# A change to a kernel

A Trainium2 kernel in raw Bass. Each change is traced through the code before it is run; then its result is given, and at the end why.

## The kernel

This version passes the check below. Parts that the changes do not touch are left out, as marked.

~~~python
from contextlib import ExitStack
import numpy as np
import concourse.bass as bass
from concourse import mybir
F32 = mybir.dt.float32
BF16 = mybir.dt.bfloat16
I32 = mybir.dt.int32
ALU = mybir.AluOpType
ACT = mybir.ActivationFunctionType
AX = mybir.AxisListType
P = 128
TOP = 0x40000000
# ... lines 13 to 18 left out
EPS = 1e-5
def bits_as_float(v):
    return float(np.array([v], np.uint32).view(np.float32)[0])
def gnn_ffn_kernel(nc, x, src, dst, etype, wf, wb, loop_w, fwd_bias, bwd_bias, self_bias,
                   wr, br, w1, b1, w2, b2, table_f, table_b, out):
    N, D = x.shape
    E = src.shape[0]
    R = wf.shape[0]
    H = w1.shape[1]
    NB = -(-N // P)
    LAST = N - (NB - 1) * P
    KC = D // P
    HC = H // P
    PAD_ROW = N * R
    EP = 125
    EC = E // EP
    PADS = P - 1
    PASSES = NB
# ... lines 37 to 42 stand in the diff
    PARTS = 21
# ... lines 44 to 49 stand in the diff
            return ctx.enter_context(nc.sbuf_tensor(name, shape, dt))
        def pb(name, shape, dt=F32):
            return ctx.enter_context(nc.psum_tensor(name, shape, dt))
        def sem(name):
            return ctx.enter_context(nc.semaphore(name))
        h_mem = sb("h_mem", [P, NB * D])
        h = h_mem[:, :].rearrange("p (b d) -> p b d", d=D)
        acc_mem = sb("acc_mem", [P, NB * (D + 1)])
        acc = acc_mem[:, :].rearrange("p (b c) -> p b c", c=D + 1)
        skeys = acc_mem[:, 0:2 * LANE].rearrange("p (a f) -> p a f", a=2)
        skeys_i = skeys.bitcast(I32)
        KEPT = NB - 3 * LANE // D
        held = h_mem[:, KEPT * D:NB * D].rearrange("p (a f) -> p a f", a=3)
        work = [acc_mem[:, (2 + a) * LANE:(3 + a) * LANE] for a in range(2)]
        work_i = [w.bitcast(I32) for w in work]
        typ_i = acc_mem[:, 4 * LANE:4 * LANE + EC].bitcast(I32)
        xt2 = acc_mem[:, 0:KC * NB * P].rearrange("p (c n) -> p c n", c=KC)
        w_mem = sb("w_mem", [P, KC * R * D])
        wrel = w_mem[:, :].rearrange("p (c r o) -> p c r o", c=KC, r=R)
        w1_sb = w_mem[:, 0:KC * H].rearrange("p (c m) -> p c m", c=KC)
        w2_sb = w_mem[:, KC * H:KC * H + HC * D].rearrange("p (c o) -> p c o", c=HC)
        g_mem = sb("g_mem", [P, HALF * (D + 1)])
        grow = g_mem[:, :].rearrange("p (s c) -> p s c", c=D + 1)
        hot_hi = g_mem[:, 0:HIST * 8].bitcast(BF16).rearrange("p (a c v) -> p a c v", a=2, v=8)
        oh_mem = sb("oh_mem", [P, 2 * HALF * P])
        onehot = oh_mem[:, :].rearrange("p (a s n) -> p a s n", a=2, s=HALF)
        hot_lo = oh_mem[:, 0:HIST * 8].bitcast(BF16).rearrange("p (a c v) -> p a c v", a=2, v=8)
        hid = oh_mem[:, 0:HC * 512].rearrange("p (c n) -> p c n", c=HC)
        stage = sb("stage", [P, 2, R * D // 2])
        keys = sb("keys", [P, PASSES * TILES + KEYS], I32)
        ends_i = [keys[:, a * EC:(a + 1) * EC] for a in range(2)]
        loop_sb = sb("loop_sb", [P, KC, D])
        ident = sb("ident", [P, P])
        iota_f = sb("iota_f", [P, P])
        xh = sb("xh", [P, 2, D])
        xts = sb("xts", [P, 2, KC, P])
        bias_bc = sb("bias_bc", [P, 4, D])
        iota_i = stage[:, 0, 448:576].bitcast(I32)
        one = stage[:, 0, 576:577]
        sgn3 = sb("sgn3", [P, 3, 8])
        small_i = sb("small_i", [P, 16], I32)
        sgn = sb("sgn", [P, 8])
        sgn2 = sb("sgn2", [P, 8])
        blkmask = xh[:, 0, 0:P]
# ... lines 94 to 98 left out
        padn = sb("padn", [P, 4])
        stats = stage[:, 1, 0:NB * 6].rearrange("p (b c) -> p b c", c=6)
        mv = sb("mv", [P, NB, 2])
        mneg = sb("mneg", [P, NB])
        rstd = sb("rstd", [P, NB])
        lt = sb("lt", [P, NB])
        rows_i = sb("rows_i", [P, 2, HALF + 3], I32)
        loc_i = sb("loc_i", [P, 2, HALF + 3], I32)
        loc_f = sb("loc_f", [P, 2, HALF + 3])
        pad_f = sb("pad_f", [P, 2, HALF + 3])
        blk_i = sb("blk_i", [1, 2, HALF + 3], I32)
        late_at = [0]
        def late(*shape):
            size = int(np.prod(shape))
            at = g_mem[:, late_at[0]:late_at[0] + size]
            late_at[0] += size
            return at if len(shape) == 1 else at.rearrange("p (a b) -> p a b", a=shape[0])
        inv = sb("inv", [P, NB])
        has = sb("has", [P, NB])
        wts = late(NB)
        key_i = late(2, NB).bitcast(I32)
        key_f = late(2, NB)
        cmp_f = stage[:, 0, 0:WAYS * NB].rearrange("p (w b) -> p w b", w=WAYS)
        cnt_f = late(2, WAYS)
        steps_f = late(WAYS + 1)
        thr = sb("thr", [P, 4])
        tie = late(4, NB)
        wr_sb = sb("wr_sb", [P, KC])
# ... lines 127 to 132 stand in the diff
        bank = [pb(f"bank{n}", [P, 512]) for n in range(8)]
        ring = bank[0:4]
        pj = bank[4:6]
# ... lines 136 to 146 stand in the diff
        gathered = [sem(f"gathered{n}") for n in range(HALF)]
        out_done = [sem("out_done0"), sem("out_done1")]
        block = ctx.enter_context(nc.Block())
        @block.sync
        def _(sp):
            for a in range(2):
                sp.sem_inc(stage_free[a], 1)
# ... lines 154 to 159 left out
            for c in range(KC):
                sp.dma_start(wrel[:, c], wf[:, c * P:(c + 1) * P, :].rearrange("r p o -> p r o")).then_inc(S["wf_in"], 16)
                sp.dma_start(loop_sb[:, c], loop_w[c * P:(c + 1) * P, :]).then_inc(S["loop_in"], 16)
                sp.dma_start(wr_sb[:, c:c + 1], wr[c * P:(c + 1) * P, :]).then_inc(S["bias_in"], 16)
            for n, b in enumerate((fwd_bias, bwd_bias, self_bias, b2)):
                sp.dma_start(bias_bc[:, n, :], b.rearrange("(a d) -> a d", a=1).broadcast_to([P, D])).then_inc(S["bias_in"], 16)
            sp.dma_start(b1_sb[:, :], b1.rearrange("(c p) -> p c", p=P), allow_slow_non_contiguous=True).then_inc(S["bias_in"], 16)
            sp.dma_start(br_sb[:, :], br.rearrange("(a d) -> a d", a=1).broadcast_to([P, 1])).then_inc(S["bias_in"], 16)
            def store_block(table, i, n):
                t = table.rearrange("(b p r) d -> b p (r d)", p=P, r=R)
                for a in range(2):
                    sp.wait_ge(S["proj_out"], n * PB + (a + 1) * (PB // 2) + 2)
                    sp.dma_start(t[bass.ds(i, 1), :, a * (R * D // 2):(a + 1) * (R * D // 2)].rearrange("a p f -> (a p) f"),
                                 stage[:, a, :]).then_inc(stored[a], 16)
                    sp.wait_ge(stored[a], (n + 1) * 16)
                    sp.sem_inc(stage_free[a], 1)
            with sp.Fori(0, NB) as i:
                store_block(table_f, i, i)
            sp.wait_ge(S["proj_done"], NB * PB)
# ... lines 179 to 187 left out
            sp.wait_ge(S["proj_done"], 2 * NB * PB)
            sp.dma_start(w1_sb, w1.rearrange("(c p) m -> p c m", p=P)).then_inc(S["ffn_in"], 16)
            sp.dma_start(w2_sb, w2.rearrange("(c p) o -> p c o", p=P)).then_inc(S["ffn_in"], 16)
            with sp.Fori(0, (NB - 1) // 2) as i:
                for a in range(2):
                    sp.wait_ge(S["fin_ready"], 2 * i + a + 2)
                    sp.dma_start(out[bass.ds(i * 2 * P + a * P, P), :], h[:, bass.ds(2 * i + a, 1), :].rearrange("p a d -> p (a d)")).then_inc(out_done[a], 16)
            sp.wait_ge(S["fin_ready"], NB + 1)
# ... lines 196 to 199 left out
        def _(pool):
            g = nc.gpsimd
            g.memset(h[:, NB - 1, :], 0.0).then_inc(S["const_ready"], 1)
            g.iota(iota_i[:, :], pattern=[[1, P]], base=0, channel_multiplier=0).then_inc(S["pool_const"], 1)
            g.iota(small_i[:, 0:8], pattern=[[0, 8]], base=0, channel_multiplier=1).then_inc(S["pool_const"], 1)
            g.iota(pad_i[:, :], pattern=[[1, P]], base=PAD_ROW, channel_multiplier=0).then_inc(S["pool_const"], 1)
            g.memset(ident[:, :], 0.0).then_inc(S["pool_const"], 1)
            g.memset(one, 1.0).then_inc(S["pool_const"], 1)
            pool.wait_ge(S["pool_const"], 5)
            g.affine_select(out=ident[:, :], in_=ident[:, :], compare_op=ALU.not_equal, fill=1.0,
                            base=0, pattern=[[-1, P]], channel_multiplier=1).then_inc(S["pool_const"], 1)
            for hot in (hot_hi, hot_lo):
                for a in range(2):
                    g.memset(hot[:, a, HIST - 6:HIST, :], 0.0).then_inc(S["pool_const"], 1)
            pool.wait_ge(S["hist_chunk"], 2 * (EC // (HIST - 6)))
            g.memset(grow[:, :, D:D + 1], 1.0).then_inc(S["pool_const"], 1)
            def gather(table, i):
                for t in range(TILES):
                    half, s = t // HALF, t % HALF
                    pool.wait_ge(S["mm_done"], TILES * i + t + 1)
                    if s == 0:
                        pool.wait_ge(S["half_ready"], 2 * i + half + 1)
                    pool.sem_inc(S["gather_go"], 1)
                    g.indirect_dma_start(grow[:, s, 0:D], None, table,
                                         bass.IndirectOffsetOnAxis(rows_i[:, half, s:s + 1], 0)).then_inc(gathered[s], 16)
            pool.wait_ge(S["pool_const"], 11)
            for a in range(2):
                pool.wait_ge(stored[a], NB * 16)
            with pool.Fori(0, PASSES) as i:
# ... lines 229 to 231 left out
            with pool.Fori(PASSES, 2 * PASSES) as i:
                gather(table_b, i)
            pool.wait_ge(S["mm_done"], 2 * PASSES * TILES + HALF)
            g.memset(ones[:, :], 1.0).then_inc(S["pool_const"], 1)
            pool.wait_ge(S["pool_const"], 12)
            g.affine_select(out=tri[:, :], in_=ones[:, :], compare_op=ALU.is_gt, fill=0.0,
                            base=0, pattern=[[1, P]], channel_multiplier=-1).then_inc(S["pool_const"], 1)
        @block.scalar
        def _(act):
            a_ = nc.scalar
# ... lines 242 to 249 stand in the diff
                a_.activation(xh[:, 0, :], h[:, bass.ds(i, 1), :].rearrange("p a d -> p (a d)"), ACT.Identity,
                              bias=mneg[:, bass.ds(i, 1)]).then_inc(S["xh_part"], 1)
                act.wait_ge(S["xh_part"], n + 1)
                a_.activation(xh[:, 1, :], xh[:, 0, :], ACT.Copy, scale=rstd[:, bass.ds(i, 1)]).then_inc(S["xh_ready"], 1)
            def copy_turned(n, odd):
                act.wait_ge(S["turned"], n + 2)
                a_.activation(xts[:, odd, :, :].rearrange("p c n -> p (c n)"), ps_t[:, odd * KC * P:(odd + 1) * KC * P],
                              ACT.Copy).then_inc(S["xt_ready"], 1)
            def one_hots(i, half):
                act.wait_ge(S["half_ready"], 2 * i + half + 1)
                for s in range(HALF):
                    a_.activation(onehot[:, half, s, :], iota_f[:, :], ACT.Abs, bias=loc_f[:, half, s:s + 1]).then_inc(S["hot_parts"], 1)
                act.wait_ge(S["hot_parts"], (2 * i + half + 1) * HALF)
                both = onehot[:, half, :, :].rearrange("p s n -> p (s n)")
                a_.activation(both, both, ACT.Relu, scale=-1.0, bias=1.0).then_inc(S["onehots_ready"], 1)
            def project_out(n, following, odd, i=None):
                if following is not None:
                    norm_block(following, n + 1)
                for k in range(PB):
                    half, at = k // (PB // 2), k % (PB // 2) * 512
                    if k == TURN_AT and following is not None:
                        copy_turned(n + 1, 1 - odd)
                    act.wait_ge(S["proj_done"], n * PB + k + 1)
                    if at == 0:
                        act.wait_ge(stage_free[half], n + 1)
                    a_.activation(stage[:, half, at:at + 512], pj[k % 2][:, :], ACT.Copy).then_inc(S["proj_out"], 1)
# ... lines 276 to 279 left out
            def project_pairs(start, stop, base):
                with act.Fori(start // 2, stop // 2) as j:
                    for a in range(2):
                        project_out(2 * j + a + base, 2 * j + a + 1, (a + base) % 2, 2 * j + a if base else None)
            act.wait_ge(S["pad_counts"], 2)
            norm_block(0, 0)
# ... lines 286 to 288 left out
            for half in range(2):
                one_hots(0, half)
            project_pairs(0, SPLIT, NB)
            act.wait_ge(S["x_in"], 64)
            project_pairs(SPLIT, NB - 1, NB)
            project_out(2 * NB - 1, None, (2 * NB - 1) % 2, NB - 1)
# ... lines 295 to 325 stand in the diff
                    links[0] += 1
                    x_.then_inc(S["dve_chain"], 1)
                dve.wait_ge(S["dve_chain"], links[0])
            dve.wait_ge(S["pool_const"], 10)
            link(v.memset(skeys[:, :, :], bits_as_float(SENTINEL)),
# ... lines 331 to 352 stand in the diff
            link(v.tensor_tensor(sgn2[:, 1:7], sgn[:, 0:6], sgn[:, 1:7], ALU.mult))
            link(v.tensor_scalar(hist_s[:, :].bitcast(I32), iota_i[:, :], 3, None, ALU.logical_shift_right),
                 v.tensor_scalar(small_i[:, 8:9], small_i[:, 0:1], 3, None, ALU.logical_shift_right),
                 v.tensor_scalar(small_i[:, 9:10], small_i[:, 0:1], 7, None, ALU.bitwise_and),
                 v.tensor_scalar(hist_c[:, :].bitcast(I32), iota_i[:, 0:64], 7, None, ALU.bitwise_and))
            link(v.tensor_copy(padn[:, 0:2], small_i[:, 8:10]),
                 v.tensor_copy(iota_f[:, :], hist_s[:, :].bitcast(I32)),
                 v.tensor_copy(sel_lo, hist_c[:, :].bitcast(I32)))
            link(v.tensor_scalar(blkmask, iota_f[:, :], padn[:, 0:1], None, ALU.is_equal),
                 v.tensor_scalar(sel_hi, iota_f[:, 0:64], padn[:, 1:2], None, ALU.is_equal),
                 v.tensor_scalar(sel_lo, sel_lo, padn[:, 1:2], None, ALU.is_equal))
            link(v.tensor_copy(iota_f[:, :], iota_i[:, :]))
            dve.wait_ge(S["edges_in"], 48)
            W = HIST - 6
            for d in range(2):
                node = ends_i[d][0:EP, :]
                link(v.tensor_scalar(work_i[0][0:EP, 0:EC], node, 10, None, ALU.logical_shift_right),
                     v.tensor_scalar(work_i[1][0:EP, 0:EC], node, 7, 7, ALU.logical_shift_right, ALU.bitwise_and))
                for c in range(EC // W):
                    n = d * (EC // W) + c
                    if n >= 2:
                        dve.wait_ge(S["hist_chunk"], n - 1)
                    for digit, hot in ((0, hot_hi), (1, hot_lo)):
                        v.tensor_tensor(hot[0:EP, n % 2, 0:W, :],
                                        work_i[digit][0:EP, c * W:(c + 1) * W].unsqueeze(2).broadcast_to([EP, W, 8]),
                                        iota_f[0:EP, 0:8].unsqueeze(1).broadcast_to([EP, W, 8]),
                                        ALU.is_equal).then_inc(S["hot_ready"], 1)
                dve.wait_ge(S["hot_ready"], 2 * (d + 1) * (EC // W))
            for d in range(2):
                dve.wait_ge(S["hist_chunk"], 2 * (EC // W))
                v.tensor_tensor(hist_s[:, :], bank[d][:, 0:P], blkmask, ALU.mult).then_inc(S["hist_masked"], 1)
                dve.wait_ge(S["hist_sum"], d + 1)
                v.tensor_tensor(hist_c[:, :], bank[2][:, 0:64], sel_lo, ALU.mult).then_inc(S["hist_picked"], 1)
                dve.wait_ge(S["hist_total"], d + 1)
# ... lines 387 to 400 left out
            v.tensor_copy(padn[:, 2:3], iota_f[:, 0:1]).then_inc(S["pad_counts"], 2)
# ... lines 402 to 413 left out
            def put(ins):
                nonlocal count
                count += 1
                ins.then_inc(done, 1)
# ... lines 418 to 462 left out
            def only_from(c, least, step):
# ... lines 464 to 469 left out
                with dve.Else():
                    if now[2] % 2 != was[2] % 2:
                        v.tensor_copy(now[0], was[0]).then_inc(done, now[1] - was[1])
                    else:
                        dve.sem_inc(done, now[1] - was[1])
            def merge_half(c, part, half, lanes):
                nonlocal cur, count
                plain = part in range(8, 15) or part > 15
                if plain:
# ... lines 479 to 486 left out
                    if part == 20 and half == 1:
                        ready()
                        dve.sem_clear(done)
# ... lines 490 to 502 left out
            with dve.Fori(0, 2) as d:
# ... lines 504 to 512 left out
                dve.sem_clear(done)
# ... lines 514 to 518 left out
            dve.wait_ge(S["turned"], NB + 2)
            link(v.tensor_copy(held[:, 0, :], skeys[:, 1, :]))
            def copy_keys(d, q, source):
                dve.wait_ge(S["keys_out"], 4 * d + q + 1)
                to = keys[:, d * PASSES * TILES:d * PASSES * TILES + KEYS].rearrange("p (r c) -> p c r", c=16)
                v.tensor_copy(to[:, 4 * q:4 * q + 4, :],
                              source[:, :].bitcast(I32).rearrange("p (c r) -> p c r", c=4)[:, :, 0:KEYS // 16]).then_inc(S["keys_copied"], 1)
# ... lines 526 to 529 left out
            dve.sem_inc(S["added"], 4)
            def stage_half(i, half, wait):
                kt = keys[:, bass.ds(i * TILES + half * HALF, HALF)]
                v.tensor_scalar(rows_i[:, half, 0:HALF], kt, (1 << ROW_BITS) - 1, None, ALU.bitwise_and).then_inc(S["cmp_ready"], 1)
                v.tensor_scalar(loc_i[:, half, 0:HALF], kt, ROW_BITS, P - 1, ALU.logical_shift_right, ALU.bitwise_and).then_inc(S["cmp_ready"], 1)
                v.tensor_scalar(blk_i[0:1, half, 0:HALF], kt[0:1, :], 24, 63,
                                ALU.logical_shift_right, ALU.bitwise_and).then_inc(S["cmp_ready"], 1)
                dve.wait_ge(S["cmp_ready"], wait + 3)
                v.tensor_scalar(pad_f[:, half, 0:HALF], rows_i[:, half, 0:HALF], float(PAD_ROW), -1000.0,
                                ALU.is_ge, ALU.mult).then_inc(S["cmp_ready"], 1)
                v.tensor_scalar(blk_i[0:1, half, 0:HALF], blk_i[0:1, half, 0:HALF], float(NB - 1), None, ALU.min).then_inc(S["cmp_ready"], 1)
                dve.wait_ge(S["cmp_ready"], wait + 5)
                v.tensor_tensor(loc_f[:, half, 0:HALF], pad_f[:, half, 0:HALF], loc_i[:, half, 0:HALF], ALU.subtract).then_inc(S["half_ready"], 1)
            for half in range(2):
                stage_half(0, half, 5 * half)
            def load_blocks(i, half):
                dve.wait_ge(S["half_ready"], 2 * i + half + 1)
                dve.sem_inc(S["blocks_go"], 1)
                _, blocks = nc.values_load_multi_w_load_instructions(
# ... lines 549 to 551 left out
            def add_tile(i, t, blk):
                dve.wait_ge(S["mm_done"], TILES * i + t + HALF + 1)
                dve.wait_ge(S["added"], TILES * i + t + 4)
                to = acc[:, bass.ds(blk, 1), :].rearrange("p a c -> p (a c)")
                v.tensor_tensor(to, ring[t % 4][:, 0:D + 1], to, ALU.add).then_inc(S["added"], 1)
            def add_tiles(i):
                for half in range(2):
                    blocks = load_blocks(i, half)
# ... lines 560 to 562 left out
            def self_loop(i):
                hb = h[:, bass.ds(i, 1), :].rearrange("p a d -> p (a d)")
                dve.wait_ge(S["self_done"], i + 1)
                v.scalar_tensor_tensor(out=hb, in0=ps_s[:, 0:D], scalar=2.0, in1=hb, op0=ALU.mult, op1=ALU.add).then_inc(S["h_ready"], 1)
                dve.wait_ge(S["h_ready"], 2 * i + 2)
                v.tensor_tensor(hb, hb, bias_bc[:, 2, :], ALU.add).then_inc(S["h_ready"], 1)
            dve.wait_ge(S["bias_in"], (KC + 6) * 16)
            bufs = [held[:, 1, :], held[:, 2, :]]
            with dve.Fori(0, 7) as c:
                for a in range(3):
                    i = 3 * c + a
                    for half in range(2):
                        blocks = load_blocks(i, half)
                        for s in range(HALF):
                            t = half * HALF + s
                            add_tile(i, t, blocks[s])
# ... lines 579 to 583 left out
            with dve.Fori(MERGED, SPLIT) as i:
                add_tiles(i)
                self_loop(i)
            for q in range(4):
                copy_keys(1, q, ps_t)
            dve.wait_ge(S["keys_copied"], 8)
            v.memset(h[:, NB - 1, :], 0.0).then_inc(S["held_free"], 1)
# ... lines 591 to 624 stand in the diff
            wt_i = wts[:, :].bitcast(I32)
            link(v.tensor_scalar(key_i[:, 0, :], wt_i, 31, None, ALU.arith_shift_right))
            link(v.tensor_scalar(key_i[:, 0, :], key_i[:, 0, :], -(1 << 31), None, ALU.bitwise_or))
            link(v.tensor_tensor(key_i[:, 0, :], key_i[:, 0, :], wt_i, ALU.bitwise_xor))
            link(v.tensor_scalar(key_i[:, 1, :], key_i[:, 0, :], 0xFFFF, None, ALU.bitwise_and))
            link(v.tensor_scalar(key_i[:, 0, :], key_i[:, 0, :], 16, 0xFFFF, ALU.logical_shift_right, ALU.bitwise_and))
            link(v.tensor_copy(key_f[:, :, :], key_i[:, :, :]))
            link(v.tensor_scalar(key_f[:, 0, NB - 1:NB], key_f[:, 0, NB - 1:NB], 1.0, None, ALU.add))
            link(v.tensor_scalar(thr[:, 2:3], small_i[:, 0:1], float(LAST), None, ALU.is_lt))
            link(v.tensor_scalar(key_f[:, 0, NB - 1:NB], key_f[:, 0, NB - 1:NB], thr[:, 2:3], -1.0, ALU.mult, ALU.add))
            link(v.tensor_scalar(steps_f[:, 0:WAYS], iota_f[:, 1:WAYS + 1], 1.0, None, ALU.mult))
            rounds = 0
            for phase in range(2):
                if phase == 1:
                    link(v.tensor_scalar(tie[:, 0, :], key_f[:, 0, :], thr[:, 0:1], None, ALU.is_equal),
                         v.tensor_scalar(tie[:, 1, :], key_f[:, 0, :], thr[:, 0:1], 65537.0, ALU.is_gt, ALU.mult),
                         v.tensor_scalar(tie[:, 2, :], key_f[:, 1, :], 1.0, None, ALU.add))
                    link(v.tensor_tensor(tie[:, 0, :], tie[:, 0, :], tie[:, 2, :], ALU.mult))
                    link(v.tensor_tensor(tie[:, 0, :], tie[:, 0, :], tie[:, 1, :], ALU.add))
                    link(v.tensor_scalar(key_f[:, 0, :], tie[:, 0, :], -1.0, None, ALU.add))
                link(v.memset(thr[:, 0:1], 0.0))
                for step in (4096.0, 256.0, 16.0, 1.0):
                    link(v.tensor_scalar(cnt_f[:, 0, :], steps_f[:, 0:WAYS], step, thr[:, 0:1], ALU.mult, ALU.add))
                    link(v.tensor_tensor(cmp_f, key_f[:, 0, :].unsqueeze(1).broadcast_to([P, WAYS, NB]),
                                         cnt_f[:, 0, :].unsqueeze(2).broadcast_to([P, WAYS, NB]), ALU.is_ge))
                    v.tensor_reduce(cnt_f[:, 1, :], cmp_f, AX.X, ALU.add).then_inc(S["wt_ready"], 1)
                    rounds += 1
                    dve.wait_ge(S["cnt_done"], rounds)
                    link(v.tensor_scalar(cnt_f[:, 1, :], ps_t[:, 0:WAYS], float(K_TOP), step, ALU.is_ge, ALU.mult))
                    link(v.tensor_reduce(thr[:, 1:2], cnt_f[:, 1, :], AX.X, ALU.add))
                    link(v.tensor_tensor(thr[:, 0:1], thr[:, 0:1], thr[:, 1:2], ALU.add))
            link(v.tensor_scalar(tie[:, 0, :], key_f[:, 0, :], thr[:, 0:1], None, ALU.is_gt))
            v.tensor_scalar(tie[:, 1, :], key_f[:, 0, :], thr[:, 0:1], None, ALU.is_equal).then_inc(S["wt_ready"], 1)
            rounds += 1
            dve.wait_ge(S["cnt_done"], rounds)
            link(v.tensor_reduce(thr[:, 1:2], ps_t[:, 0:NB], AX.X, ALU.add),
                 v.tensor_copy(tie[:, 2, :], ps_t[:, NB:2 * NB]),
                 v.memset(key_f[:, 1, :], 0.0))
            link(v.tensor_scalar(thr[:, 1:2], thr[:, 1:2], -1.0, float(K_TOP), ALU.mult, ALU.add),
                 v.tensor_tensor_scan(tie[:, 3, :], tie[:, 2, :], key_f[:, 1, :], 0.0, ALU.add, ALU.add))
            link(v.tensor_tensor(tie[:, 3, :], tie[:, 3, :], tie[:, 2, :], ALU.subtract))
            link(v.tensor_tensor(tie[:, 3, :], tie[:, 3, :], ps_t[:, 2 * NB:3 * NB], ALU.add))
            link(v.tensor_scalar(tie[:, 3, :], tie[:, 3, :], thr[:, 1:2], None, ALU.is_lt))
# ... lines 668 to 695 stand in the diff
                for c in range(5):
                    n = 5 * d + c
                    pe.wait_ge(S["hot_ready"], 2 * n + 2)
                    for k in range(W):
                        last = te.matmul(bank[d][:, 0:P], hot_hi[0:EP, n % 2, 16 * k:16 * k + 16, :].rearrange("p c v -> p (c v)"),
                                         hot_lo[0:EP, n % 2, 16 * k:16 * k + 16, :].rearrange("p c v -> p (c v)"),
                                         start=c == 0 and k == 0, stop=c == 4 and k == W - 1)
                    last.then_inc(S["hist_chunk"], 1)
            for d in range(2):
                pe.wait_ge(S["hist_masked"], d + 1)
                te.matmul(bank[2][:, 0:64], hist_s[:, :], sel_hi, start=True, stop=True).then_inc(S["hist_sum"], 1)
                pe.wait_ge(S["hist_picked"], d + 1)
                te.matmul(bank[3][0:64, 0:1], hist_c[:, :], one, start=True, stop=True).then_inc(S["hist_total"], 1)
            def turn_block(n, odd):
                pe.wait_ge(S["xh_ready"], n + 1)
                for c in range(KC):
                    at = (odd * KC + c) * P
                    last = te.transpose(ps_t[:, at:at + P], xh[:, 1, c * P:(c + 1) * P], ident[:, :])
                last.then_inc(S["turned"], 1)
            def project_bank(n, k, odd):
                pe.wait_ge(S["proj_out"], PB * n + k + 1)
                for c in range(KC):
                    last = te.matmul(pj[k % 2][:, :], xts[:, odd, c, :], wrel[:, c, 2 * k:2 * k + 2, :].rearrange("p r o -> p (r o)"),
                                     start=c == 0, stop=c == KC - 1)
                last.then_inc(S["proj_done"], 1)
            def project(n, odd):
                pe.wait_ge(S["xt_ready"], n + 2)
# ... lines 723 to 726 left out
            pe.wait_ge(S["wf_in"], KC * 16)
# ... lines 728 to 732 left out
            def turn_keys(d, lanes, q, to):
                for c in range(4):
                    at = (4 * q + c) * P
                    last = te.transpose(to[:, c * P:(c + 1) * P], lanes[:, at:at + P], ident[:, :])
                last.then_inc(S["keys_out"], 1)
# ... lines 738 to 740 left out
            def sum_tile(i, t):
                half, s = t // HALF, t % HALF
                if s == 0:
                    pe.wait_ge(S["onehots_ready"], 2 * i + half + 1)
                pe.wait_ge(S["added"], TILES * i + t + (3 if t < 2 else 1))
                pe.wait_ge(gathered[s], 32 * i + 16 * half + 16)
                te.matmul(ring[t % 4][:, 0:D + 1], onehot[:, half, s, :], grow[:, s, :], start=True, stop=True).then_inc(S["mm_done"], 1)
            pe.wait_ge(S["wb_in"], KC * 16)
            pe.wait_ge(S["loop_in"], KC * 16)
            def forward_pass(i, odd, turn_next):
                n = i + NB
                pe.wait_ge(S["xt_ready"], n + 2)
                pe.wait_ge(S["h_ready"], 2 * i + 1)
                for c in range(KC):
                    last = te.matmul(ps_s[:, 0:D], xts[:, odd, c, :], loop_sb[:, c, :], start=c == 0, stop=c == KC - 1)
                last.then_inc(S["self_done"], 1)
                for t in range(2):
                    sum_tile(i, t)
                for k in range(PB):
                    if k == TURN_AT and turn_next:
                        turn_block(n + 1, 1 - odd)
# ... lines 762 to 764 left out
            with pe.Fori(0, SPLIT // 2) as j:
# ... lines 766 to 768 left out
            pe.wait_ge(S["xt_ready"], SPLIT + NB + 2)
            for q in range(4):
                if q:
                    pe.wait_ge(S["keys_copied"], 4 + q)
                turn_keys(1, held[:, 0, :], q, ps_t)
            pe.wait_ge(S["keys_copied"], 8)
            with pe.Fori(SPLIT // 2, (NB - 1) // 2) as j:
                for a in range(2):
                    forward_pass(2 * j + a, (a + NB) % 2, True)
            forward_pass(NB - 1, (2 * NB - 1) % 2, False)
# ... lines 779 to 820 stand in the diff
       "b1": "L0_ffn_b1", "w2": "L0_ffn_w2", "b2": "L0_ffn_b2"}
def kernel(**inputs):
    import concourse.bacc as bacc
    from concourse.bass_utils import run_bass_kernel_spmd
    nc = bacc.Bacc("TRN2", target_bir_lowering=False, num_devices=1)
    arrays, args = {}, {}
    for name, given in INS.items():
# ... lines 828 to 832 left out
    rows = -(-n // P) * P * rels
    for name in ("table_f", "table_b"):
        args[name] = nc.dram_tensor(name, (rows, d), F32).ap()
# ... lines 836 to 839 left out
~~~

## The check

Each version is built for the chip and then run in the instruction-level simulator with its race detector on. The run must end, and the outputs must be finite and agree with the reference within bounds. A version can fail by a data race, a semaphore race, a deadlock, NaN or inf, wrong values, a read of memory that it has not written, or a refusal by the build. The simulator fills memory that was never written with NaN and refuses most reads of bytes that still belong to an earlier tile.

## Change 1, to the kernel above

~~~diff
--- before.py
+++ after.py
@@ -37,6 +37,7 @@
     KEYS = 107 * 16
     K_TOP = max(1, N // 2) - 1
     assert EP * EC == E and EC + PADS <= LANE and N <= 1 << 13 and D == 256
+    assert NB % 7 == 0 and NB % 4 == 1
     assert PASSES * TILES * P >= E + NB * PADS and KEYS >= (PASSES + 1) * TILES
     SENTINEL = TOP | (NB << 24) | PAD_ROW
     PB = R * D // 512
@@ -44,6 +45,8 @@
     MERGED = 7 * 3
     SPLIT = MERGED + 1
     TURN_AT = PB - 2
+    CHUNK = 7
+    EARLY = 4
     WAYS = 15
     with ExitStack() as ctx:
         def sb(name, shape, dt=F32):
@@ -127,6 +130,7 @@
         b1_sb = sb("b1_sb", [P, HC])
         br_sb = sb("br_sb", [P, 1])
         wsel = late(NB)
+        y_kept = w_mem[:, KC * H + HC * D:KC * H + HC * D + EARLY * 4 * D].rearrange("p (b d) -> p b d", d=D)
         ybuf = late(2, D)
         tri = late(P)
         ones = late(P)
@@ -136,11 +140,11 @@
         ps_t = bank[6]
         ps_s = bank[7]
         names = ("x_in edges_in bias_in wf_in wb_in loop_in ffn_in const_ready dve_chain stats_ready "
-                 "var_ready std_ready hot_ready hist_chunk hist_masked hist_sum hist_picked hist_total pad_counts "
+                 "hot_ready hist_chunk hist_masked hist_sum hist_picked hist_total pad_counts "
                  "keys_out keys_copied sorted_ready held_free stage_done xh_part xh_ready turned xt_ready "
-                 "proj_done proj_out half_ready hot_parts onehots_ready mm_done added self_done h_ready folded "
-                 "wt_done wt_ready cmp_ready cnt_done z_ready hid_done hid_ready "
-                 "y_done y_ready fin_ready gather_go blocks_go pool_const thr_done xt2_ready wt_mask").split()
+                 "proj_done proj_out half_ready hot_parts onehots_ready mm_done added self_done h_ready "
+                 "wt_done wt_ready cmp_ready cnt_done y_out loop_chain fin_steps hid_done hid_ready "
+                 "y_done fin_ready gather_go blocks_go pool_const xt2_ready wt_mask").split()
         S = {n: sem(n) for n in names}
         stored = [sem("stored_lo"), sem("stored_hi")]
         stage_free = [sem("stage_free_lo"), sem("stage_free_hi")]
@@ -242,8 +246,6 @@
             act.sem_inc(S["proj_out"], 2)
             act.sem_inc(S["xt_ready"], 1)
             act.sem_inc(S["xt2_ready"], 1)
-            act.wait_ge(S["var_ready"], 1)
-            a_.activation(lt[:, :], rstd[:, :], ACT.Sqrt).then_inc(S["std_ready"], 1)
             act.wait_ge(S["stats_ready"], 1)
             def norm_block(i, n):
                 act.wait_ge(S["turned"], n + 1)
@@ -295,31 +297,40 @@
             with act.Fori(PASSES, 2 * PASSES - 1) as i:
                 for half in range(2):
                     one_hots(i + 1, half)
-            act.wait_ge(S["var_ready"], 2)
-            a_.activation(lt[:, :], rstd[:, :], ACT.Sqrt).then_inc(S["std_ready"], 1)
-            act.wait_ge(S["stats_ready"], 2)
-            with act.Fori(0, NB) as i:
-                act.wait_ge(S["z_ready"], i + 1)
-                norm_block(i, i + 2 * NB)
-                act.wait_ge(S["turned"], i + 2 * NB + 2)
-                a_.activation(xts[:, 0, :, :].rearrange("p c n -> p (c n)"), ps_t[:, 0:KC * P], ACT.Copy).then_inc(S["xt_ready"], 1)
-                a_.activation(xt2[:, :, bass.ds(i * P, P)], ps_t[:, 0:KC * P].rearrange("p (c n) -> p c n", c=KC),
-                              ACT.Copy).then_inc(S["xt2_ready"], 1)
-            def hidden(n, base, width):
+            def norm_chunk(c):
+                act.wait_ge(S["stats_ready"], c + 2)
+                with act.Fori(CHUNK * c, CHUNK * (c + 1)) as i:
+                    norm_block(i, i + 2 * NB)
+                    act.wait_ge(S["turned"], i + 2 * NB + 2)
+                    a_.activation(xts[:, 0, :, :].rearrange("p c n -> p (c n)"), ps_t[:, 0:KC * P], ACT.Copy).then_inc(S["xt_ready"], 1)
+                    a_.activation(xt2[:, :, bass.ds(i * P, P)], ps_t[:, 0:KC * P].rearrange("p (c n) -> p c n", c=KC),
+                                  ACT.Copy).then_inc(S["xt2_ready"], 1)
+            def hidden(g, width):
                 for m in range(HC):
-                    act.wait_ge(S["hid_done"], base + m + 1)
+                    act.wait_ge(S["hid_done"], g * HC + m + 1)
                     a_.activation(hid[:, m, 0:width], bank[m % 2][:, 0:width], ACT.Gelu_apprx_tanh,
                                   bias=b1_sb[:, m:m + 1]).then_inc(S["hid_ready"], 1)
-            with act.Fori(0, (NB - 1) // 4) as i:
-                act.wait_ge(S["y_done"], 4 * i + 1)
-                hidden(i, i * HC, 4 * P)
-            act.wait_ge(S["y_done"], NB)
-            hidden((NB - 1) // 4, (NB - 1) // 4 * HC, P)
+            def keep(g):
+                for q in range(4):
+                    act.wait_ge(S["y_done"], 4 * g + q + 1)
+                    a_.activation(y_kept[:, 4 * g + q, :], bank[2 + q][:, 0:D], ACT.Copy).then_inc(S["y_out"], 1)
+            norm_chunk(0)
+            act.wait_ge(S["ffn_in"], 32)
+            for g in range(EARLY):
+                hidden(g, 4 * P)
+                keep(g)
+                for c in range(2 * g + 1, min(2 * g + 3, NB // CHUNK)):
+                    norm_chunk(c)
+            with act.Fori(EARLY, NB // 4) as g:
+                act.wait_ge(S["y_done"], 4 * g)
+                hidden(g, 4 * P)
+            act.wait_ge(S["y_done"], NB - 1)
+            hidden(NB // 4, P)
         @block.vector
         def _(dve):
             v = nc.vector
             links = [0]
-            for name in ("h_ready", "fin_ready", "z_ready"):
+            for name in ("h_ready", "fin_ready"):
                 dve.sem_inc(S[name], 1)
             def link(*ins):
                 for x_ in ins:
@@ -331,22 +342,32 @@
                  v.tensor_copy(iota_f[:, :], iota_i[:, :]))
             def statistics(b):
                 return v.bn_stats(stats[:, b, :], h[:, b, :])
-            def finish_statistics(n):
-                link(v.tensor_scalar(mneg[:, :], mv[:, :, 0], -1.0, None, ALU.mult),
-                     v.tensor_scalar(rstd[:, :], mv[:, :, 1], 1.0, EPS, ALU.mult, ALU.add))
-                v.tensor_copy(mv[:, :, 1], rstd[:, :]).then_inc(S["var_ready"], 1)
-                dve.wait_ge(S["std_ready"], n)
-                dve.wait_ge(S["var_ready"], n)
-                link(v.reciprocal(rstd[:, :], lt[:, :]))
-                link(v.tensor_tensor(lt[:, :], rstd[:, :], rstd[:, :], ALU.mult))
-                link(v.tensor_tensor(lt[:, :], lt[:, :], mv[:, :, 1], ALU.mult))
-                link(v.tensor_scalar(lt[:, :], lt[:, :], -0.5, 1.5, ALU.mult, ALU.add))
-                link(v.tensor_tensor(rstd[:, :], rstd[:, :], lt[:, :], ALU.mult))
-                v.tensor_copy(stats[:, 0, 0:1], rstd[:, 0:1]).then_inc(S["stats_ready"], 1)
+            local = [0]
+            def step(*ins):
+                for x_ in ins:
+                    local[0] += 1
+                    x_.then_inc(S["loop_chain"], 1)
+                dve.wait_ge(S["loop_chain"], local[0])
+            def end_steps():
+                local[0] = 0
+                dve.sem_clear(S["loop_chain"])
+            def finish_statistics(mean, var, neg, inv_std, t):
+                step(v.tensor_scalar(neg, mean, -1.0, None, ALU.mult),
+                     v.tensor_scalar(var, var, 1.0, EPS, ALU.mult, ALU.add))
+                step(v.tensor_scalar(t.bitcast(I32), var.bitcast(I32), 1, None, ALU.logical_shift_right))
+                step(v.tensor_scalar(inv_std.bitcast(I32), t.bitcast(I32), -1.0, float(0x5F3759DF), ALU.mult, ALU.add))
+                for _ in range(3):
+                    step(v.tensor_tensor(t, inv_std, inv_std, ALU.mult))
+                    step(v.tensor_tensor(t, t, var, ALU.mult))
+                    step(v.tensor_scalar(t, t, -0.5, 1.5, ALU.mult, ALU.add))
+                    step(v.tensor_tensor(inv_std, inv_std, t, ALU.mult))
             dve.wait_ge(S["x_in"], 32)
             link(*[statistics(b) for b in range(NB)])
             link(*[v.bn_aggr(mv[:, b, :], stats[:, b, :]) for b in range(NB)])
-            finish_statistics(1)
+            link(v.tensor_copy(inv[:, :], mv[:, :, 1]))
+            finish_statistics(mv[:, :, 0], inv[:, :], mneg[:, :], rstd[:, :], lt[:, :])
+            end_steps()
+            v.tensor_copy(padn[:, 3:4], iota_f[:, 0:1]).then_inc(S["stats_ready"], 1)
             link(*[v.tensor_scalar(small_i[:, 8 + b:9 + b], small_i[:, b:b + 1], b, 1,
                                    ALU.logical_shift_right, ALU.bitwise_and) for b in range(7)])
             link(v.tensor_scalar(sgn[:, 0:7], small_i[:, 8:15], -2.0, 1.0, ALU.mult, ALU.add))
@@ -591,34 +612,39 @@
             with dve.Fori(SPLIT, PASSES) as i:
                 add_tiles(i)
                 self_loop(i)
-            def fold(d):
+            def fold_scales(d):
                 dve.wait_ge(S["added"], (d + 1) * PASSES * TILES + 4)
                 dve.wait_ge(S["h_ready"], 2 * NB + 1)
                 link(v.tensor_scalar(inv[:, :], acc[:, :, D], 1.0, None, ALU.max),
                      v.tensor_scalar(has[:, :], acc[:, :, D], 1.0, None, ALU.min))
                 link(v.reciprocal(inv[:, :], inv[:, :]))
                 link(v.tensor_tensor(inv[:, :], inv[:, :], has[:, :], ALU.mult))
-                with dve.Fori(0, NB) as i:
-                    hb = h[:, bass.ds(i, 1), :].rearrange("p a d -> p (a d)")
-                    at = acc[:, bass.ds(i, 1), 0:D].rearrange("p a d -> p (a d)")
-                    v.scalar_tensor_tensor(out=hb, in0=at, scalar=inv[:, bass.ds(i, 1)], in1=hb,
-                                           op0=ALU.mult, op1=ALU.add).then_inc(S["folded"], 1)
-                    dve.wait_ge(S["folded"], 2 * (i + d * NB) + 1)
-                    v.scalar_tensor_tensor(out=hb, in0=bias_bc[:, d, :], scalar=has[:, bass.ds(i, 1)], in1=hb,
-                                           op0=ALU.mult, op1=ALU.add).then_inc(S["folded"], 1)
-                dve.wait_ge(S["folded"], 2 * (d + 1) * NB)
-            fold(0)
+            def fold_chunk(d, c):
+                rows = [h[:, bass.ds(c * CHUNK + b, 1), :].rearrange("p a d -> p (a d)") for b in range(CHUNK)]
+                step(*[v.scalar_tensor_tensor(
+                    out=rows[b], in0=acc[:, bass.ds(c * CHUNK + b, 1), 0:D].rearrange("p a d -> p (a d)"),
+                    scalar=inv[:, bass.ds(c * CHUNK + b, 1)], in1=rows[b], op0=ALU.mult, op1=ALU.add) for b in range(CHUNK)])
+                step(*[v.scalar_tensor_tensor(
+                    out=rows[b], in0=bias_bc[:, d, :], scalar=has[:, bass.ds(c * CHUNK + b, 1)],
+                    in1=rows[b], op0=ALU.mult, op1=ALU.add) for b in range(CHUNK)])
+                return rows
+            fold_scales(0)
+            with dve.Fori(0, NB // CHUNK) as c:
+                fold_chunk(0, c)
+                end_steps()
             link(v.memset(acc_mem[:, :], 0.0))
             with dve.Fori(PASSES, 2 * PASSES) as i:
                 add_tiles(i)
-            fold(1)
-            link(*[statistics(b) for b in range(NB)])
-            link(*[v.bn_aggr(mv[:, b, :], stats[:, b, :]) for b in range(NB)])
-            finish_statistics(2)
-            with dve.Fori(0, NB) as i:
-                hb = h[:, bass.ds(i, 1), :].rearrange("p a d -> p (a d)")
-                dve.wait_ge(S["xh_ready"], 2 * NB + i + 1)
-                v.tensor_tensor(hb, hb, xh[:, 1, :], ALU.add).then_inc(S["z_ready"], 1)
+            fold_scales(1)
+            with dve.Fori(0, NB // CHUNK) as c:
+                rows = fold_chunk(1, c)
+                step(*[v.bn_stats(stats[:, b, :], rows[b]) for b in range(CHUNK)])
+                step(*[v.bn_aggr(mv[:, b, :], stats[:, b, :]) for b in range(CHUNK)])
+                step(v.tensor_copy(lt[:, 0:CHUNK], mv[:, 0:CHUNK, 1]))
+                finish_statistics(mv[:, 0:CHUNK, 0], lt[:, 0:CHUNK], mneg[:, bass.ds(c * CHUNK, CHUNK)],
+                                  rstd[:, bass.ds(c * CHUNK, CHUNK)], lt[:, CHUNK:2 * CHUNK])
+                end_steps()
+                v.tensor_copy(padn[:, 3:4], iota_f[:, 0:1]).then_inc(S["stats_ready"], 1)
             dve.wait_ge(S["wt_done"], NB)
             link(v.tensor_scalar(wts[:, :], ps_s[:, 0:NB], br_sb[:, 0:1], None, ALU.add))
             link(v.tensor_scalar(wts[:, :], wts[:, :], 0.0, None, ALU.add))
@@ -668,28 +694,31 @@
             link(v.tensor_tensor(tie[:, 3, :], tie[:, 3, :], tie[:, 1, :], ALU.mult))
             link(v.tensor_tensor(tie[:, 3, :], tie[:, 3, :], tie[:, 0, :], ALU.add))
             link(v.tensor_tensor(wsel[:, :], tie[:, 3, :], wts[:, :], ALU.mult))
-            v.tensor_copy(thr[:, 3:4], thr[:, 1:2]).then_inc(S["thr_done"], 1)
-            def finish_block(i, q):
+            def finish_block(i, second):
                 hb = h[:, bass.ds(i, 1), :].rearrange("p a d -> p (a d)")
-                dve.wait_ge(S["y_done"], i + 2)
-                v.tensor_tensor(ybuf[:, q % 2, :], bank[4 + q][:, 0:D], bias_bc[:, 3, :], ALU.add).then_inc(S["y_ready"], 1)
-                dve.wait_ge(S["y_ready"], i + 1)
-                v.scalar_tensor_tensor(out=hb, in0=ybuf[:, q % 2, :], scalar=wsel[:, bass.ds(i, 1)], in1=hb,
+                v.tensor_scalar(ybuf[:, 0, :], hb, mneg[:, bass.ds(i, 1)], rstd[:, bass.ds(i, 1)],
+                                ALU.add, ALU.mult).then_inc(S["fin_steps"], 1)
+                v.tensor_tensor(ybuf[:, 1, :], second, bias_bc[:, 3, :], ALU.add).then_inc(S["fin_steps"], 1)
+                dve.wait_ge(S["fin_steps"], 3 * i + 1)
+                v.tensor_tensor(hb, hb, ybuf[:, 0, :], ALU.add).then_inc(S["fin_steps"], 1)
+                dve.wait_ge(S["fin_steps"], 3 * i + 3)
+                v.scalar_tensor_tensor(out=hb, in0=ybuf[:, 1, :], scalar=wsel[:, bass.ds(i, 1)], in1=hb,
                                        op0=ALU.mult, op1=ALU.add).then_inc(S["fin_ready"], 1)
-            dve.wait_ge(S["z_ready"], NB + 1)
-            with dve.Fori(0, (NB - 1) // 4) as i:
+                dve.wait_ge(S["fin_ready"], i + 2)
+            dve.wait_ge(S["y_out"], 4 * EARLY)
+            with dve.Fori(0, 4 * EARLY) as i:
+                finish_block(i, y_kept[:, bass.ds(i, 1), :].rearrange("p a d -> p (a d)"))
+            with dve.Fori(EARLY, NB // 4) as g:
                 for q in range(4):
-                    if q:
-                        dve.wait_ge(S["fin_ready"], 4 * i + q + 1)
-                    finish_block(4 * i + q, q)
-            dve.wait_ge(S["fin_ready"], NB)
-            finish_block(NB - 1, 0)
+                    dve.wait_ge(S["y_done"], 4 * g + q + 1)
+                    finish_block(4 * g + q, bank[2 + q][:, 0:D])
+            dve.wait_ge(S["y_done"], NB)
+            finish_block(NB - 1, bank[2][:, 0:D])
         @block.tensor
         def _(pe):
             te = nc.tensor
             pe.sem_inc(S["mm_done"], HALF)
             pe.sem_inc(S["turned"], 1)
-            pe.sem_inc(S["y_done"], 1)
             W = HIST // 16
             pe.wait_ge(S["pool_const"], 10)
             for d in range(2):
@@ -779,42 +808,59 @@
             with pe.Fori(PASSES, 2 * PASSES) as i:
                 for t in range(TILES):
                     sum_tile(i, t)
-            with pe.Fori(0, NB) as i:
-                pe.wait_ge(S["xt2_ready"], i + 1)
-                turn_block(i + 2 * NB, 0)
-                pe.wait_ge(S["xt2_ready"], i + 2)
-                for c in range(KC):
-                    last = te.matmul(ps_s[:, bass.ds(i, 1)], xts[:, 0, c, :], wr_sb[:, c:c + 1],
-                                     start=c == 0, stop=c == KC - 1)
-                last.then_inc(S["wt_done"], 1)
-            pe.wait_ge(S["pool_const"], 13)
-            for n in range(8):
+            def norm_chunk(c):
+                with pe.Fori(CHUNK * c, CHUNK * (c + 1)) as i:
+                    pe.wait_ge(S["xt2_ready"], i + 1)
+                    turn_block(i + 2 * NB, 0)
+                    pe.wait_ge(S["xt2_ready"], i + 2)
+                    for k in range(KC):
+                        last = te.matmul(ps_s[:, bass.ds(i, 1)], xts[:, 0, k, :], wr_sb[:, k:k + 1],
+                                         start=k == 0, stop=k == KC - 1)
+                    last.then_inc(S["wt_done"], 1)
+            def count_round(n):
+                if n == 0:
+                    pe.wait_ge(S["pool_const"], 13)
                 pe.wait_ge(S["wt_ready"], n + 1)
-                te.matmul(ps_t[:, 0:WAYS], ones[:, :], cnt_f[:, 1, :], start=True, stop=True).then_inc(S["cnt_done"], 1)
-            pe.wait_ge(S["wt_ready"], 9)
-            te.matmul(ps_t[:, 0:2 * NB], ones[:, :], tie[:, 0:2, :].rearrange("p a b -> p (a b)"), start=True, stop=True)
-            te.matmul(ps_t[:, 2 * NB:3 * NB], tri[:, :], tie[:, 1, :], start=True, stop=True).then_inc(S["cnt_done"], 1)
-            def ffn_group(first, base, width, blocks):
+                if n < 8:
+                    te.matmul(ps_t[:, 0:WAYS], ones[:, :], cnt_f[:, 1, :], start=True, stop=True).then_inc(S["cnt_done"], 1)
+                else:
+                    te.matmul(ps_t[:, 0:2 * NB], ones[:, :], tie[:, 0:2, :].rearrange("p a b -> p (a b)"), start=True, stop=True)
+                    te.matmul(ps_t[:, 2 * NB:3 * NB], tri[:, :], tie[:, 1, :], start=True, stop=True).then_inc(S["cnt_done"], 1)
+            def ffn_group(g, width, blocks, rounds=0):
                 for m in range(HC):
                     if m >= 2:
-                        pe.wait_ge(S["hid_ready"], base + m - 1)
+                        pe.wait_ge(S["hid_ready"], g * HC + m - 1)
                     for c in range(KC):
-                        last = te.matmul(bank[m % 2][:, 0:width], w1_sb[:, c, m * P:(m + 1) * P], xt2[:, c, bass.ds(first * P, width)],
-                                         start=c == 0, stop=c == KC - 1)
+                        last = te.matmul(bank[m % 2][:, 0:width], w1_sb[:, c, m * P:(m + 1) * P],
+                                         xt2[:, c, bass.ds(g * 4 * P, width)], start=c == 0, stop=c == KC - 1)
                     last.then_inc(S["hid_done"], 1)
-                pe.wait_ge(S["hid_ready"], base + HC)
+                    if rounds and m % 2:
+                        count_round(m // 2)
                 for q in range(blocks):
-                    if q == 0:
-                        pe.wait_ge(S["fin_ready"], first + 1)
                     for m in range(HC):
-                        last = te.matmul(bank[4 + q][:, 0:D], hid[:, m, q * P:(q + 1) * P], w2_sb[:, m, :],
+                        if q == 0:
+                            pe.wait_ge(S["hid_ready"], g * HC + m + 1)
+                        last = te.matmul(bank[2 + q][:, 0:D], hid[:, m, q * P:(q + 1) * P], w2_sb[:, m, :],
                                          start=m == 0, stop=m == HC - 1)
                     last.then_inc(S["y_done"], 1)
+                    if rounds:
+                        count_round(4 + q)
+            norm_chunk(0)
             pe.wait_ge(S["ffn_in"], 32)
-            pe.wait_ge(S["thr_done"], 1)
-            with pe.Fori(0, (NB - 1) // 4) as i:
-                ffn_group(4 * i, i * HC, 4 * P, 4)
-            ffn_group(NB - 1, (NB - 1) // 4 * HC, P, 1)
+            for g in range(EARLY):
+                if g:
+                    pe.wait_ge(S["y_out"], 4 * g)
+                ffn_group(g, 4 * P, 4, rounds=9 if g == EARLY - 1 else 0)
+                for c in range(2 * g + 1, min(2 * g + 3, NB // CHUNK)):
+                    norm_chunk(c)
+            pe.wait_ge(S["y_out"], 4 * EARLY)
+            count_round(8)
+            ffn_group(EARLY, 4 * P, 4)
+            with pe.Fori(EARLY + 1, NB // 4) as g:
+                pe.wait_ge(S["fin_ready"], 4 * g + 1)
+                ffn_group(g, 4 * P, 4)
+            pe.wait_ge(S["fin_ready"], NB)
+            ffn_group(NB // 4, P, 1)
 INS = {"x": "x", "src": "src", "dst": "dst", "etype": "edge_type_16", "wf": "L0_gnn_Wf", "wb": "L0_gnn_Wb",
        "loop_w": "L0_gnn_loop_weight", "fwd_bias": "L0_gnn_forward_bias", "bwd_bias": "L0_gnn_backward_bias",
        "self_bias": "L0_gnn_self_bias", "wr": "L0_ffn_wr", "br": "L0_ffn_br", "w1": "L0_ffn_w1",
~~~

### Trace

**Step 1. The hunks in order.**
1. Adds `assert NB % 7 == 0 and NB % 4 == 1`.
2. Adds `CHUNK = 7` and `EARLY = 4`.
3. `y_kept` is a new view of `w_mem` behind the w1 and w2 columns.
4. Drops semaphores `var_ready`, `std_ready`, `folded`, `z_ready`, `y_ready`, `thr_done`; adds `y_out`, `loop_chain`, `fin_steps`.
5. ScalarE loses the first Sqrt.
6. ScalarE's final part becomes `norm_chunk`, `hidden`, `keep`; it writes `xh`, `xts`, `xt2`, `hid`, `y_kept` and reads banks 0 to 6.
7. VectorE's `finish_statistics` becomes a bit-pattern inverse root with Newton rounds; it touches `inv`, `lt`, `mneg`, `rstd`, `loop_chain`.
8. `fold` is split into `fold_scales` and `fold_chunk`; for direction 1 the statistics run per chunk and each chunk raises `stats_ready`. It reads `acc` and writes `h`, `stats`, `mv`.
9. `finish_block` recomputes the normalised row in `ybuf` and takes y from `y_kept` or banks 2 to 5.
10. TensorE loses its `y_done` credit; norm chunks, count rounds and FFN groups are interleaved.

**Step 2. Sizes.** `N <= 1 << 13` gives NB at most 64. Multiples of 7 that are 1 mod 4 are 21 and 49; the loop `dve.Fori(SPLIT, PASSES)` with SPLIT = 22 leaves NB = 49. D = 256, so KC = 2, and there are 7 chunks of 7 blocks. `count_round(m // 2)` on odd m followed by `count_round(4 + q)` fits HC = 8, so H = 1024. The `y_kept` view then starts at 2048 + 2048 = 4096 and ends at 4096 + 16 · 256 = 8192. `w_mem` holds 512 · R columns, which is 8192 for R = 16. R itself is not printed; with R = 8 the view would not fit. That stays open, since the input shapes are left out.

**Step 3. Does the new inverse root have legal operands and ordered steps?** `step` waits for `loop_chain` to reach every increment issued so far, so each result is complete before the next read. `end_steps` clears only after that wait, and only VectorE increments and waits on it. The value `0x5F3759DF` minus the halved pattern is rounded in fp32, since the VectorE page gives fp32 computation inside; that loses some low bits of the guess. Three Newton rounds recover them. Within a chunk, `lt[:, 0:7]` and `lt[:, 7:14]` are disjoint. Nothing fails here.

**Step 4. Semaphore counts of the group pipeline.** TensorE in `ffn_group(0)` raises `hid_done` to 8; ScalarE's `hidden(0)` waits 1 to 8 and raises `hid_ready` to 8. TensorE then raises `y_done` to 4, and `keep(0)` waits 1 to 4 and raises `y_out` to 4. For g = 1, TensorE waits `y_out` ≥ 4, so banks 2 to 5 are free. The chunk order is the same on both engines: g = 0 takes chunks 1 and 2, g = 1 takes 3 and 4, g = 2 takes 5 and 6, g = 3 none. Group 3 reads blocks 12 to 15, in chunks 1 and 2, already turned. Count rounds sit in group 3 and, the last one, behind it, after all turns, so `ps_t` is no longer used by `turn_block`. In the late loop, g = 5 waits `fin_ready` ≥ 21, which is the initial 1 plus blocks 0 to 19. No cycle appears.

**Step 5. What does ScalarE wait for before it writes `xt2`?** The first chain ends with one increment of `stats_ready`, giving 1. In the direction 1 loop each trip ends with `v.tensor_copy(padn[:, 3:4], iota_f[:, 0:1]).then_inc(S["stats_ready"], 1)`. So after chunk 0 the value is 2. `norm_chunk(0)` waits `act.wait_ge(S["stats_ready"], c + 2)`, which is 2. ScalarE therefore starts on block 0 when only acc blocks 0 to 6 are folded. Before the change, `stats_ready` reached 2 only after `fold(1)` had gone through all 49 blocks.

**Step 6. Do the `xt2` bytes still hold sums that VectorE needs?** The two views share memory:
- `xt2 = acc_mem[:, 0:KC * NB * P].rearrange("p (c n) -> p c n", c=KC)` puts half c = 0 in columns 0 to 6271 and half c = 1 in columns 6272 to 12543.
- `acc` block b takes columns 257b to 257b + 256.

For i = 0 ScalarE writes `xt2[:, :, 0:128]`, that is columns 0 to 127 and columns 6272 to 6399. The first run is in acc block 0, already folded. The second lies in acc block 24, which is columns 6168 to 6424. Block 24 belongs to chunk 3.

For the whole of chunk 0 the second run covers 6272 to 7167, which is acc blocks 24 to 27 (block 27 starts at 6939 and ends at 7195). All of them are read by `fold_chunk(1, 3)`.

**Step 7. Does anything order that write against the read?** VectorE's loop is `fold_chunk`, `bn_stats`, `bn_aggr`, `finish_statistics`, `end_steps`, the `padn` copy. Its only waits are on `loop_chain`. It waits on no ScalarE or TensorE count between chunks, so the ScalarE write is not before the VectorE read by any semaphore. In the other direction, ScalarE waits for `stats_ready` 2, `turned` and `xh_part`; `turned` comes from TensorE, which waits `xh_ready` and `xt2_ready`. None of these carries VectorE past chunk 0. The engines run independently and are ordered only by semaphores, as the Trainium skill's architecture page says. The read of block 24 and the write of columns 6272 to 6399 are unordered.

A middle trip confirms it: `norm_chunk(1)` waits 3 and writes 7168 to 8063, acc blocks 27 to 31, folded in chunks 3 and 4. The final `norm_chunk(6)` waits 8, after all folds, and is safe.

The timing does not rescue the values either. Chunk 3's fold comes only after two further chunks of VectorE work, while ScalarE's first `xt2` write needs one block's normalising, turning and copying. The likely effect is that rows 24 and on are folded from transposed activations, finite but wrong.

**Step 8. Remaining places, briefly.** `finish_block` reads `h`, `mneg`, `rstd` after `y_out` ≥ 16; ScalarE's last reads of `h` in chunk 6 precede `keep(3)` in its queue, and `xh_part` has been waited on. The `one` and `stats` views of `stage` are used as before, after the stores. The fold of direction 0 has no such trouble, since ScalarE touches no `xt2` then.

**Step 9. Weighing.** The overlap of `xt2` half 1 with unfolded `acc` blocks is there on every schedule and no semaphore closes it, so a data race should be reported on `acc_mem` between ScalarE's `xt2` copy and VectorE's fold. Wrong values would follow if it were not reported. The unseen R leaves a smaller chance of a build refusal at `y_kept`. The forecast is a data race.

Verdict before the run: it fails with a data race (chance of passing: 4 in 100).

### Result

The version failed with a data race.

~~~text
RaceCondition: Single-core race (core 0)
READ(acc_mem) without proper synchronization with prior op WRITE(acc_mem) which is Activation instruction #4610, but this READ is only synchronized with Activation instructions through #4606.
Prior Instruction I-1584 : ACT Activation out=[dt.float32@acc_mem_set:R[Activation_tmp_1582][[12593, 128], [6272, 2], [1, 128]]] in=[dt.float32@bank6_set:[[512, 128], [1, 256]], 0, 1, 0] func=ActivationFunctionType.Copy  update:S[xt2_ready]++1
Current Instruction I-6213 : DVE TensorScalarPtr out=[dt.float32@h_mem_set:R[DVE_tmp_6211][[12544, 128], [1, 256]]] in=[dt.float32@acc_mem_set:R[DVE_tmp_6218][[12593, 128], [1, 256]], dt.float32@inv_set:R[DVE_tmp_6222][[49, 128], [1, 1]], dt.float32@h_mem_set:R[DVE_tmp_6211][[12544, 128], [1, 256]]] op0=AluOpType.mult reverse0=False op1=AluOpType.add reverse1=False apply_transpose=False is_tensor_scalar_addr=False is_scalar_tensor_tensor=True is_tensor_tensor_scan=False negate_second_output=False  update:S[loop_chain]++1
~~~

## Trying a fix

Steps 6 and 7 found this: I-1584 is ScalarE's `xt2` copy, whose `[6272, 2]` step reaches unfolded `acc` blocks, and I-6213 is VectorE's read in `fold_chunk`. Interleaving the halves confines block i to columns 256i to 256i + 255, below 257(i + 1), keeping the overlap.

~~~diff
--- before.py
+++ after.py
@@ -67,5 +67,5 @@
         work_i = [w.bitcast(I32) for w in work]
         typ_i = acc_mem[:, 4 * LANE:4 * LANE + EC].bitcast(I32)
-        xt2 = acc_mem[:, 0:KC * NB * P].rearrange("p (c n) -> p c n", c=KC)
+        xt2 = acc_mem[:, 0:KC * NB * P].rearrange("p (n c) -> p c n", c=KC)
         w_mem = sb("w_mem", [P, KC * R * D])
         wrel = w_mem[:, :].rearrange("p (c r o) -> p c r o", c=KC, r=R)
~~~

After chunk c, `acc` is folded below column 1799(c + 1), while `norm_chunk(c)` writes only below 1792(c + 1), so `stats_ready` now covers every write. The view's shape and total of 12544 columns stay; writer and matmuls use the same mapping. New is a step of two elements in the copy's output and the moving operand. The group counts close. A later fault in the rewritten tail or numerical drift remains the main risk. Chance of passing: 84 in 100.

The patched version passed the check.

The pass confirms the check's finding is gone and the interleaved `xt2` is read as it is written; it was not run on a chip. The patch cures the fault: each write now falls in `acc` columns already folded, with no wait added and the overlap kept. It gives up only unit step in the copy's output and the moving operand. The code shows no other place that needs mending.

## Why change 1 failed

The rule that decides the case is in the Trainium skill's architecture page: engines run independently and only semaphores order them, so a write into bytes that another engine has still to read needs a wait that covers that read. Before the change, `stats_ready` reached 2 only after all of `fold(1)`, which covered every `acc` block. A chip is harmed too, since activations can replace unread sums.

The trace in hindsight. Steps 5 to 7 decided it, and they hold. Recounted, the second run of `norm_chunk(0)` touches `acc` blocks 24 to 27 and that of `norm_chunk(1)` blocks 27 to 31, as those steps have it.

The message's `[49, 128]` stride on `inv_set` confirms NB = 49. Step 2's doubt about R rested on shapes left out; the patched version keeps `y_kept` unchanged and passes the check, so that doubt is settled and is no fault. HC = 8 was inferred from the round numbers. Step 7's claim about wrong values was not seen in a run, since the race stopped the check first. Step 8 is wrong to place the uses of both `stage` views after the stores: the histogram matmul into `bank[3]` reads `one`, and the first `statistics` calls write `stats`, before any store. The change leaves those early uses in place, so the slip does not touch the verdict.

To carry over. When a whole-phase wait becomes a per-chunk wait and the output reuses the input's memory, compute for each chunk the columns it writes in every outer slice of the view, and check that those input blocks have already been read.
